# A change to a kernel

A Trainium2 kernel in raw Bass. Each change is traced through the code before it is run; then its result is given, and at the end why.

## The inputs

From the reference program:

~~~python
kernel_name = 'mk_flamingo_gated_d4_seqx_r8_97fbf6'
~~~

The reference program's inputs, by name, type and shape:

~~~text
x: float32 [2, 512, 128]
ctx_1024: float32 [2, 77, 128]
mask_1x1xSxS2_bk1: bool [1, 1, 512, 77]
mask_BxSx1_ik1: int32 [2, 512, 1]
g_xattn: float32 [4]
g_ffn: float32 [4]
L0_xattn_Wq: float32 [128, 128]
L0_xattn_Wk: float32 [128, 128]
L0_xattn_Wv: float32 [128, 128]
L0_xattn_Wp: float32 [128, 128]
L0_xattn_bp: float32 [128]
L0_xattn_lq1: float32 [4]
L0_xattn_lk1: float32 [4]
L0_xattn_lq2: float32 [4]
L0_xattn_lk2: float32 [4]
L0_xattn_subln_w: float32 [8]
L0_ffn_router_w: float32 [128, 8]
L0_ffn_w1: float32 [8, 128, 512]
L0_ffn_w2: float32 [8, 512, 128]
L1_xattn_Wq: float32 [128, 128]
L1_xattn_bq: float32 [128]
L1_xattn_Wk: float32 [128, 128]
L1_xattn_bk: float32 [128]
L1_xattn_Wv: float32 [128, 128]
L1_xattn_bv: float32 [128]
L1_xattn_Wo: float32 [128, 128]
L1_xattn_bo: float32 [128]
L1_ffn_W_r: float32 [128, 128]
L1_ffn_W_k: float32 [128, 128]
L1_ffn_W_v: float32 [128, 128]
L1_ffn_mu_r: float32 [128]
L1_ffn_mu_k: float32 [128]
L2_xattn_Wq: float32 [128, 128]
L2_xattn_bq: float32 [128]
L2_xattn_Wk: float32 [128, 128]
L2_xattn_bk: float32 [128]
L2_xattn_Wv: float32 [128, 128]
L2_xattn_bv: float32 [128]
L2_xattn_Wo: float32 [128, 128]
L2_xattn_bo: float32 [128]
L2_ffn_router_w: float32 [8, 128]
L2_ffn_router_bias: float32 [8]
L2_ffn_sw1: float32 [128, 256]
L2_ffn_sw3: float32 [128, 256]
L2_ffn_sw2: float32 [256, 128]
L2_ffn_ew1: float32 [8, 128, 128]
L2_ffn_ew2: float32 [8, 128, 128]
L3_xattn_Wq: float32 [128, 128]
L3_xattn_bq: float32 [128]
L3_xattn_Wk: float32 [128, 128]
L3_xattn_bk: float32 [128]
L3_xattn_Wv: float32 [128, 128]
L3_xattn_bv: float32 [128]
L3_xattn_Wo: float32 [128, 128]
L3_xattn_bo: float32 [128]
L3_ffn_mosa_router_w: float32 [128, 8]
L3_ffn_mosa_wqkv: float32 [128, 8, 192]
L3_ffn_mosa_wo: float32 [512, 128]
L3_ffn_dense_wqkv: float32 [128, 8, 192]
L3_ffn_dense_wo: float32 [512, 128]
~~~

## The kernel

This version passes the check below. Parts that the changes do not touch are left out, as marked.

~~~python
from contextlib import ExitStack
import numpy as np
import concourse.bass as bass
from concourse import mybir
F32 = mybir.dt.float32
I32 = mybir.dt.int32
U8 = mybir.dt.uint8
ALU = mybir.AluOpType
ACT = mybir.ActivationFunctionType
AX = mybir.AxisListType
D = 128
B = 2
T = 512
N = B * T
NT = N // 128
TB = T // 128
SK = 77
E = 8
CAP = N // E
F = 512
EPS = 1e-5
# ... lines 22 to 25 left out
        dict(layer=2, nsub=2, nh=8, qd=64, mrow=64, scale=8 ** -0.5),
        dict(layer=3, nsub=2, nh=4, qd=64, mrow=64, scale=128 ** -0.5)]
for _c in ATTN:
    _c["rows"] = _c["nh"] * SK
    _c["chunks"] = [(c, min(128, _c["rows"] - c)) for c in range(0, _c["rows"], 128)]
NHD = 8
HP = 64
ROT = 32
SEL = T // 8
def signals(c):
# ... lines 36 to 47 stand in the diff
    at, out = 0, {}
    for name, w in widths:
        out[name] = (at, at + w)
        at += w
    out["_"] = at
    return out
CONST = columns(("ident", 128), ("center", 128), ("tri", 128), ("ones", 128), ("mean", 1),
                ("head8", 16), ("head8mean", 16), ("block8", 128), ("firstw", 64), ("slot0", 64),
# ... lines 56 to 111 left out
def build(nc, A, out):
    with ExitStack() as ctx:
        sems = {}
        def S(name):
            if name not in sems:
                sems[name] = ctx.enter_context(nc.semaphore(name))
            return sems[name]
        def sb(name, shape, dt=F32):
            return ctx.enter_context(nc.sbuf_tensor(name, shape, dt))
        PS = ctx.enter_context(nc.psum_tensor("PS", [128, 8, 512], F32))
# ... lines 122 to 147 left out
        mask3f = sb("mask3", [128, N])
        mask3 = mask3f[:].bitcast(I32)
        def C(name, p=128):
            lo, hi = CONST[name]
            return cst[0:p, lo:hi]
# ... lines 153 to 155 left out
        def V(name, p=128, j=None):
            lo, hi = COLS[name]
            return cols[0:p, lo:hi] if j is None else cols[0:p, lo + j:lo + j + 1]
# ... lines 159 to 161 left out
        ident = C("ident")
        sq = sb("sq", [128, B, T])
        xc = sb("xc", [128, B, T])
        veps = sb("veps", [128, B, TB])
        rstd = sb("rstd", [128, B, TB])
        mhalf = sb("mhalf", [128, 64])
        hp = sb("hp", [128, B, T + 1])
        h = [hp[:, b, 1:T + 1] for b in range(B)]
        tg = sb("tg", [128, 8])
        small = sb("small", [128, 16])
# ... lines 172 to 185 stand in the diff
        G = OT[:].rearrange("p b z t -> p b (z t)")
        qf = OT[:, 0]
        den4 = sb("den4", [32, 4, T])
        den = den4[0:8]
        rec = sb("rec", [128, B, TB, 32])
        att = sb("att", [128, B, T])
        rms = sb("rms", [128, B, 64])
        rmsr = sb("rmsr", [128, B, TB, 16])
        yb = sb("yb", [128, B, T])
        keep = wmoe[:, E * F:E * F + 5 * T].rearrange("p (c t) -> p c t", c=5)
        mbias = sb("mbias", [128, TB, SK])
        sm = wmoe[:, 0:4 * 308].rearrange("p (n k) -> p n k", n=2)
        pool_iota = sb("pool_iota", [128, 1024])
# ... lines 199 to 202 left out
        eo = sb("eo", [128, 2, 128])
        destb = sq[:].rearrange("p b t -> p (b t)")
        gateb = xc[:].rearrange("p b t -> p (b t)")
        kf = sb("kf", [SK, B, 128])
# ... lines 207 to 213 stand in the diff
        GT = [[sq[:, 0, :], sq[:, 1, :], xc[:, 0, :], xc[:, 1, :]], [PT[:, q, :] for q in range(4)]]
        xg = att[:, 0, :]
        sqk = OT[0:64, 0]
        spv = OT[0:64, 1]
        spp = att[0:64, 1, :]
        spo = yb[0:64, 0, :]
        sdiff = yb[0:64, 1, :]
# ... lines 221 to 231 left out
        loads = [[("xT", x[:]), ("const", cst[:])],
# ... lines 233 to 235 left out
                 [("wa2", wa2[:]), ("minus1", keys[64:72, 0:half_]), ("maskr", maskr[:]), ("maskq", maskq[:]),
                  ("mask3", mask3)],
                 [("sw13", sw13[:]), ("sw2", sw2[:]), ("ew1", wlate[:, 0:1024]), ("ew2", wlate[:, 1024:2048])],
                 [("wa3", wa3[:]), ("minus2", keys[64:68, half_:half_ + 16 * SK])],
                 [("const3", cst3[:]), ("wd", wd[:]), ("wod", wod[:]), ("wom", wom[:])],
                 [("wm", wm[:])]]
        lot = {name: n for n, group in enumerate(loads) for name, _ in group}
        @block.sync
        def _(sp):
            for n, group in enumerate(loads):
# ... lines 246 to 251 stand in the diff
                    elif len(shape) == 4:
                        src = src.rearrange("p (a b c) -> p a b c", a=shape[1], b=shape[2])
                    sp.dma_start(dst, src).then_inc(S(f"loaded_{n}"), 16)
            for b in range(B):
                sp.wait_ge(S("x_ready"), 2 * 8 + b + 1 - 2)
                sp.dma_start(out[:, b * T:(b + 1) * T], x[:, b * T:(b + 1) * T]).then_inc(S("stored"), 16)
            sp.wait_ge(S("stored"), 16 * B)
# ... lines 259 to 261 left out
        class Chain:
            def __init__(self, eng, name):
                self.eng, self.name, self.n = eng, name, 0
            def __call__(self, ins):
                self.n += 1
                ins.then_inc(S(self.name), 1)
# ... lines 268 to 270 left out
        def _(pe):
            def mm(o, l, r, start=True, stop=True):
                return nc.tensor.matmul(o, l, r, start=start, stop=stop, skip_group_check=True)
            def layernorm(i):
                for b in range(B):
# ... lines 276 to 279 left out
                    else:
                        pe.wait_ge(S("x_ready"), k - 2)
                    mm(PS[:, 2 * b, :], C("center"), xb[b]).then_inc(S("ln_centered"), 1)
# ... lines 283 to 288 left out
                for b in range(B):
                    k = 2 * i + b + 1
                    pe.wait_ge(S("ln_rstd"), k)
                    for t in range(TB):
                        last = nc.tensor.transpose(PS[:, 2 * b + 1, t * 128:(t + 1) * 128],
                                                   rstd[:, b, t:t + 1].to_broadcast([128, 128]), ident)
                    last.then_inc(S("ln_bcast"), 1)
            def attention(a, i, w, kbias):
                c = ATTN[a]
# ... lines 298 to 304 stand in the diff
                              ctxr[:, :, 0:SK])
                last.then_inc(s_("keys"), 1)
                for b in range(B):
                    if b == 1:
                        pe.wait_ge(s_("v_placed"), before(a, "v_placed") + 1)
                    for j, (c0, m) in enumerate(chunks):
# ... lines 311 to 314 left out
                    last.then_inc(s_("values"), 1)
                layernorm(i)
                pe.wait_ge(s_("k_placed"), before(a, "k_placed") + 1)
                for b in range(B):
                    pe.wait_ge(S("ln_h"), 2 * i + b + 1)
                    if a == 0:
                        mm(PS[:, 4 + b, :], w[:, 0, :], h[b]).then_inc(s_("query"), 1)
                    else:
                        if b == 1:
                            pe.wait_ge(s_("v_placed"), before(a, "v_placed") + 2)
                        for s in range(nsub):
                            mm(PS[0:qd, 4 + 2 * b + s, :], w[:, 0, s * qd:(s + 1) * qd], h[b]).then_inc(s_("query"), 1)
# ... lines 327 to 332 stand in the diff
                        pe.wait_ge(s_("k_built"), before(a, "k_built") + nsub * (b + 1))
                        pe.wait_ge(s_("q_placed"), before(a, "q_placed") + nsub * (b + 1))
                    for t in range(TB):
                        n = TB * u + t
# ... lines 337 to 355 stand in the diff
                    pe.wait_ge(s_("max_placed"), before(a, "max_placed") + u + 1)
                    def pv(j):
                        g = u * nc_ + j
                        m = chunks[j][1]
                        pe.wait_ge(s_("p_masked" if a == 1 else "probs"), before(a, "p_masked" if a == 1 else "probs") + g + 1)
                        if j == 0 and u > 0:
                            pe.wait_ge(s_("o_taken"), before(a, "o_taken") + u)
                        last = mm(PS[0:64 + nh, 6, :], VA[a][0:m, b, s % 2, j, :], PT[0:m, g % 4, :],
                                  start=(j == 0), stop=(j == nc_ - 1))
                        last.then_inc(s_("weighed"), 1)
                    for j, (c0, m) in enumerate(chunks):
# ... lines 367 to 412 stand in the diff
                for b in range(B):
                    pe.wait_ge(S("ln_h"), 2 + b + 1)
                    for t in range(TB):
                        n = b * TB + t
                        nc.tensor.transpose(PS[:, 4 + b, t * 128:(t + 1) * 128], h[b][:, t * 128:(t + 1) * 128], ident)
# ... lines 418 to 421 left out
                mm(PS[:, 7, 0:64], C("ones"), rt[:, 4, :], start=False).then_inc(S("moe_cum"), 1)
# ... lines 423 to 455 left out
                def combine(e):
                    pe.wait_ge(S("moe_eo"), e + 1)
                    pe.wait_ge(S("moe_GT"), e + 1)
                    for k in range(2):
                        last = mm(PS[:, 2 + k, :], eo[:, e % 2, :], G[:, e % 2, k * 512:(k + 1) * 512],
                                  start=(e == 0), stop=(e == E - 1))
                    last.then_inc(S("moe_combined"), 1)
# ... lines 463 to 470 left out
            def linear():
# ... lines 472 to 499 left out
                for b in range(B):
                    pe.wait_ge(S("lin_att"), b + 1)
                    mm(PS[:, 6 + b, :], wa1[:, 3, :], att[:, b, :]).then_inc(S("lin_proj"), 1)
            def rwkv():
                layernorm(3)
                arrived(pe, "wf1")
                for b in range(B):
                    pe.wait_ge(S("mix_in"), 2 * b + 1)
                    mm(PS[:, 4 + 2 * b, :], wf1[:, 0, :], xc[:, b, :]).then_inc(S("mix_up"), 1)
                    pe.wait_ge(S("mix_in"), 2 * b + 2)
                    mm(PS[:, 5 + 2 * b, :], wf1[:, 1, :], sq[:, b, :]).then_inc(S("mix_up"), 1)
                for b in range(B):
                    pe.wait_ge(S("mix_k2"), b + 1)
                    mm(PS[:, 2 * b, :], wf1[:, 2, :], att[:, b, :]).then_inc(S("mix_v"), 1)
            def experts():
# ... lines 515 to 523 left out
                def ups(n):
                    j, b = divmod(n, 2)
                    if n >= 2:
                        pe.wait_ge(S("ex_act"), n - 1)
                        pe.wait_ge(S("ex_prod"), n - 1)
                    if j < 2:
                        mm(PS[:, 2 + n % 2, :], sw13[:, 0, j * 128:(j + 1) * 128], h[b]).then_inc(S("ex_up"), 1)
                        mm(PS[:, 4 + n % 2, :], sw13[:, 1, j * 128:(j + 1) * 128], h[b]).then_inc(S("ex_up"), 1)
# ... lines 532 to 538 stand in the diff
                    pe.wait_ge(S("ex_prod"), n + 1)
                    w = sw2[:, j, :] if j < 2 else ew2[:, j - 2, :]
                    mm(PS[:, b, :], w, PTB[:, n % 4, :], start=(j == 0), stop=(j == 9)).then_inc(S("ex_down"), 1)
                ups(0)
                for n in range(1, 21):
# ... lines 544 to 553 left out
            def final_layer():
# ... lines 555 to 570 left out
                pe.wait_ge(S("pool_set"), POOL_SET["last"])
# ... lines 572 to 587 left out
                def maxima(u):
                    pe.wait_ge(S("d_max"), u + 1)
                    if u > 1:
                        pe.wait_ge(S("d_rec"), u - 1)
                    for t in range(TB):
                        last = nc.tensor.transpose(PS[0:1, 7, t * 128:(t + 1) * 128], mxd[:, u % 2, t:t + 1], ident)
                    last.then_inc(S("d_max_row"), 1)
                def dens(u):
                    pe.wait_ge(S("d_taken"), u + 1)
                    pe.wait_ge(S("d_max_placed"), min(u + 2, 16))
                    for t in range(TB):
                        last = mm(PS[:, 7, t:t + 1], denr[0:1, u % 2, t * 128:(t + 1) * 128], C("ones", 1)[:, 0:1])
                    last.then_inc(S("d_dens"), 1)
                def shifted(u, k):
# ... lines 602 to 730 left out
        def _(act):
            A_ = nc.scalar.activation
            def layernorm(i):
                for b in range(B):
                    act.wait_ge(S("ln_centered"), 2 * i + b + 1)
                    A_(sq[:, b, :], PS[:, 2 * b, :], ACT.Square).then_inc(S("ln_act"), 1)
                    nc.scalar.copy(xc[:, b, :], PS[:, 2 * b, :]).then_inc(S("ln_act"), 1)
            def attention(a, i, kbias, obias, kfunc, qbias):
                c = ATTN[a]
                nsub, nh, qd, mr = c["nsub"], c["nh"], c["qd"], c["mrow"]
                s_ = lambda n: S("at_" + n)
                act.wait_ge(s_("keys"), before(a, "keys") + 1)
                for s in range(nsub):
                    src = PS[0:qd, 4 + s // 2, (s % 2) * 154:(s % 2) * 154 + 154]
                    dst = kT[0:qd, s, :]
                    if a > 0:
                        last = A_(dst, src, kfunc, bias=V(kbias, qd, s))
                    else:
# ... lines 749 to 754 stand in the diff
                            act.wait_ge(s_("query"), before(a, "query") + b + 1)
                            nc.scalar.copy(QA[0:qd, b, s, :],
                                           PS[s * qd:(s + 1) * qd, 4 + b, :]).then_inc(s_("q_placed"), 1)
                        else:
                            act.wait_ge(s_("query"), before(a, "query") + nsub * b + s + 1)
                            A_(QA[0:qd, b, s, :], PS[0:qd, 4 + 2 * b + s, :], ACT.Identity,
# ... lines 761 to 769 stand in the diff
                        if g >= 4:
# ... lines 771 to 782 stand in the diff
                    act.wait_ge(S("moe_logits"), b + 1)
                    nc.scalar.copy(htok[:, b * TB:(b + 1) * TB, :],
                                   PS[:, 4 + b, :].rearrange("p (t f) -> p t f", t=TB)).then_inc(S("moe_htok"), 1)
                act.wait_ge(S("moe_diff"), 1)
                A_(rt[:, 2, :], rt[:, 1, :], ACT.Exp).then_inc(S("moe_exp"), 1)
                act.wait_ge(S("moe_slots"), 1)
                for k in range(2):
                    nc.scalar.copy(destb[:, k * 512:(k + 1) * 512], PS[:, 4 + k, :]).then_inc(S("moe_bcopied"), 1)
                act.wait_ge(S("moe_slots"), 2)
                for k in range(2):
                    nc.scalar.copy(gateb[:, k * 512:(k + 1) * 512], PS[:, 6 + k, :]).then_inc(S("moe_bcopied"), 1)
                for e in range(E):
# ... lines 795 to 797 left out
                    A_(hid[:, e % 2, :], PS[:, 4 + e % 2, :], ACT.Gelu_apprx_tanh).then_inc(S("moe_gelu"), 1)
            def linear():
                layernorm(2)
                for b in range(B):
                    act.wait_ge(S("lin_num"), b + 1)
                    nc.scalar.copy(yb[:, b, :], PS[:, 2 * b, :]).then_inc(S("lin_numc"), 1)
                for b in range(B):
                    act.wait_ge(S("lin_proj"), b + 1)
                    act.wait_ge(S("lin_att"), b + 1)
                    A_(yb[:, b, :], PS[:, 6 + b, :], ACT.Identity, bias=V("bo1")).then_inc(S("lin_y"), 1)
            def rwkv():
                layernorm(3)
                for b in range(B):
                    act.wait_ge(S("mix_up"), 2 * b + 1)
                    A_(yb[:, b, :], PS[:, 4 + 2 * b, :], ACT.Sigmoid).then_inc(S("mix_act"), 1)
                    act.wait_ge(S("mix_up"), 2 * b + 2)
                    A_(PTB[:, b, :], PS[:, 5 + 2 * b, :], ACT.Relu).then_inc(S("mix_act"), 1)
            def experts():
                layernorm(5)
                act.wait_ge(S("ex_logits"), 1)
                A_(rt[:, 0, :], PS[:, 6, 0:64], ACT.Sigmoid).then_inc(S("ex_sig"), 1)
                for n in range(20):
# ... lines 820 to 826 stand in the diff
                        act.wait_ge(S("ex_prod"), n - 3)
                    A_(PTB[:, 4 + n % 4, :], PS[:, 2 + n % 2, :],
                       ACT.Silu if n < 4 else ACT.Gelu).then_inc(S("ex_act"), 1)
            def final_layer():
                layernorm(7)
                act.wait_ge(S("sp_cleared"), 1)
                for b in range(B):
                    act.wait_ge(S("sp_router"), b + 1)
                    nc.scalar.copy(wk[32 * b:32 * b + 8, :], PS[0:8, 4 + b, :]).then_inc(S("sp_work"), 1)
# ... lines 836 to 853 left out
                for u in range(NU):
                    r, z = divmod(u, 2)
                    act.wait_ge(S("d_max_row"), u + 1)
                    nc.scalar.copy(QK[64:65, r % 2, z, :], PS[0:1, 7, :]).then_inc(S("d_max_placed"), 1)
                    for k in range(4):
# ... lines 859 to 862 left out
                        A_(PTB[:, g % 8, k * 128:512], PS[:, 4 + g % 2, k * 128:512], ACT.Exp,
                           scale=HP ** -0.5).then_inc(S("d_probs"), 1)
                        if k == 0 and z == 0 and r + 1 < NU // 2:
                            pair(r + 1)
                for b in range(B):
# ... lines 868 to 870 left out
                    nc.scalar.copy(xg, PS[:, 2, :]).then_inc(S("sp_x"), 1)
                    for q in range(4):
                        act.wait_ge(S("sp_turned"), 4 * b + q + 1)
                        nc.scalar.copy(GT[b][q], PS[:, 4 + q % 2, :]).then_inc(S("sp_GT"), 1)
# ... lines 875 to 877 left out
                    for j in range(2):
                        nc.scalar.copy(sqk[:, j, :], PS[64 * j:64 * j + 64, 0, :]).then_inc(S("sp_qk_placed"), 1)
# ... lines 880 to 882 left out
                    nc.scalar.copy(spv[:, 0, :], PS[0:64, 3, :]).then_inc(S("sp_v_placed"), 1)
                    if b:
                        act.wait_ge(S("sp_factor"), b)
                    A_(sps[:, 0, :], PS[0:64, 4, 0:8], ACT.Sigmoid).then_inc(S("sp_gate"), 1)
                    act.wait_ge(S("sp_diff"), b + 1)
                    A_(spp, sdiff, ACT.Exp, scale=HP ** -0.5).then_inc(S("sp_p"), 1)
                    act.wait_ge(S("sp_pT"), b + 1)
                    nc.scalar.copy(spv[:, 1, :], PS[0:64, 2, :]).then_inc(S("sp_pT_placed"), 1)
                    act.wait_ge(S("sp_o"), b + 1)
                    nc.scalar.copy(spo, PS[0:64, 3, :]).then_inc(S("sp_o_placed"), 1)
            arrived(act, "cols")
            A_(tg[:], V("g"), ACT.Tanh).then_inc(S("gates"), 1)
            act.wait_ge(S("lam_dots"), 2)
            A_(small[:, 2:4], small[:, 0:2], ACT.Exp).then_inc(S("gates"), 1)
# ... lines 897 to 905 left out
        def _(dve):
            link = Chain(dve, "dve_own")
            v = nc.vector
            def layernorm(i):
                for b in range(B):
                    dve.wait_ge(S("ln_var"), 2 * i + b + 1)
                    v.tensor_scalar(veps[:, b, :], PS[:, 2 * b + 1, 0:TB], EPS, None, ALU.add).then_inc(S("ln_veps"), 1)
                for b in range(B):
# ... lines 914 to 916 left out
                    v.tensor_tensor(h[b], xc[:, b, :], PS[:, 2 * b + 1, :], ALU.mult).then_inc(S("ln_h"), 1)
            def widen(dst, src, width):
                n = src.shape[2]
                return v.tensor_copy(dst.rearrange("p (t n w) -> p t n w", t=TB, n=n),
                                     src.unsqueeze(3).to_broadcast([128, TB, n, width]))
            def residual(b, gate):
                v.scalar_tensor_tensor(xb[b], yb[:, b, :], tg[:, gate:gate + 1], xb[b], ALU.mult,
                                       ALU.add).then_inc(S("x_ready"), 1)
            def attention(a, i, layer):
                c = ATTN[a]
                nsub, nh, qd = c["nsub"], c["nh"], c["qd"]
                chunks = c["chunks"]
# ... lines 929 to 931 left out
                for b in range(B):
                    dve.wait_ge(s_("values"), before(a, "values") + b + 1)
# ... lines 934 to 942 left out
                    last.then_inc(s_("v_placed"), 1)
                layernorm(i)
                units = [(b, s) for b in range(B) for s in range(nsub)]
                def maxima(u):
                    b, s = units[u]
                    for t in range(TB):
                        n = TB * u + t
                        dve.wait_ge(s_("scores"), before(a, "scores") + n + 1)
                        nb = c["rows"] // 308
                        src = PS[:, 2 * (n % 2):2 * (n % 2) + nb, 0:308].rearrange("p j (h k) -> p j h k", k=SK)
                        if a == 1:
                            dst = sm[:, n % 2, :].rearrange("p (j h k) -> p j h k", j=2, k=SK)
                            for j in range(2):
                                ins = v.tensor_tensor(dst[:, j], src[:, j],
                                                      mbias[:, t, :].unsqueeze(1).to_broadcast([128, 4, SK]), ALU.add)
                            link(ins)
                            src = dst
# ... lines 960 to 1009 stand in the diff
                link(v.tensor_tensor(v3(tmp), v3(vals), m.unsqueeze(2).to_broadcast([128, 8, 8]), ALU.is_equal))
                link(v.tensor_tensor(tmp, tmp, C("firstw"), ALU.mult))
                link(v.tensor_reduce(m, v3(tmp), AX.X, ALU.max))
                link(v.tensor_tensor(v3(out_), v3(tmp), m.unsqueeze(2).to_broadcast([128, 8, 8]), ALU.is_equal))
            v3 = lambda t: t.rearrange("p (t e) -> p t e", e=8)
            def moe():
# ... lines 1016 to 1023 left out
                for t in range(1, NT):
                    ins = v.tensor_tensor(rt[:, 4, t * 8:t * 8 + 8], rt[:, 4, t * 8 - 8:t * 8], rt[:, 3, t * 8 - 8:t * 8],
# ... lines 1026 to 1028 left out
                ins.then_inc(S("moe_prefix"), 1)
# ... lines 1030 to 1040 left out
                dve.wait_ge(S("pool_set"), POOL_SET["iota"])
# ... lines 1042 to 1061 left out
            def linear():
# ... lines 1063 to 1066 left out
                v.tensor_copy(vs[:], PS[0:SK, 4, 256:512].rearrange("p (b f) -> p b f", b=B)).then_inc(S("lin_kf"), 1)
# ... lines 1068 to 1071 left out
                v.tensor_tensor(ksh[:], PS[:, 5, 256:288].rearrange("p (b f) -> p b f", b=B),
                                C("head8").unsqueeze(1).to_broadcast([128, B, 16]), ALU.mult).then_inc(S("lin_kvm"), 1)
                for b in range(B):
                    dve.wait_ge(S("lin_q"), b + 1)
                    link(v.tensor_scalar(qf[:, b, :], PS[:, 6 + b, :], V("bq1"), 8 ** -0.5, ALU.add, ALU.mult))
                    v.tensor_scalar(qf[:, b, :], qf[:, b, :], 0.0, 1e-6, ALU.max, ALU.add).then_inc(S("lin_qf"), 1)
                for b in range(B):
# ... lines 1079 to 1081 left out
                    widen(xc[:, b, :], rmsr[:, b, :, :], 8).then_inc(S("lin_rec"), 1)
                for b in range(B):
                    dve.wait_ge(S("lin_bcast"), b + 1)
                    dve.wait_ge(S("lin_numc"), b + 1)
                    v.tensor_tensor(att[:, b, :], yb[:, b, :], PS[:, 2 * b + 1, :], ALU.mult).then_inc(S("lin_att"), 1)
# ... lines 1087 to 1089 left out
            def rwkv():
                layernorm(3)
                for b in range(B):
                    dve.wait_ge(S("ln_h"), 2 * 3 + b + 1)
                    for mu, dst in ((0, xc), (1, sq)):
                        link(v.tensor_scalar(dst[:, b, :], hp[:, b, 0:T], small[:, 6 + mu:7 + mu], None, ALU.mult))
                        v.scalar_tensor_tensor(dst[:, b, :], h[b], V("mur" if mu == 0 else "muk"), dst[:, b, :],
                                               ALU.mult, ALU.add).then_inc(S("mix_in"), 1)
# ... lines 1098 to 1137 left out
            def final_layer():
# ... lines 1139 to 1147 left out
                def maxima(u):
                    dve.wait_ge(S("d_scores"), u + 1)
                    link(v.tensor_tensor(PS[:, 0:4, 384:512], PS[:, 0:4, 384:512],
                                         C3("causal").unsqueeze(1).to_broadcast([128, 4, 128]), ALU.add))
                    for t in range(TB):
                        ins = v.tensor_reduce(mxd[:, u % 2, t:t + 1], PS[:, t, (3 - t) * 128:512], AX.X, ALU.max)
                    ins.then_inc(S("d_max"), 1)
# ... lines 1155 to 1202 left out
                for t in range(1, TB):
                    ins = v.tensor_tensor(selT[:, 1, t * 16:t * 16 + 16], selT[:, 1, t * 16 - 16:t * 16],
# ... lines 1205 to 1207 left out
                ins.then_inc(S("sp_prefix"), 1)
# ... lines 1209 to 1219 left out
                for b in range(B):
# ... lines 1221 to 1230 left out
                    v.tensor_tensor(sqk[0:32, :, :], sqk[0:32, :, :], trig[:, 2:4, :], ALU.add).then_inc(S("sp_roped"), 1)
# ... lines 1232 to 1246 left out
                    for z in range(2):
                        ins = v.tensor_tensor(
# ... lines 1249 to 1252 left out
                    ins.then_inc(S("sp_zs"), 1)
                    for q in range(4):
# ... lines 1255 to 1257 left out
                        widen(wide[:, n % 2, :], recd[:, b, :, 2 * q:2 * q + 2], 64).then_inc(S("d_wide"), 1)
# ... lines 1259 to 1262 left out
                    v.scalar_tensor_tensor(xb[b], PS[:, 6 + b, :], tg[:, 7:8], xb[b], ALU.mult,
                                           ALU.add).then_inc(S("x_ready"), 1)
            arrived(dve, "cols", "const")
            link(v.tensor_tensor(small[:, 8:12], V("lq1"), V("lk1"), ALU.mult))
            v.tensor_reduce(small[:, 0:1], small[:, 8:12], AX.X, ALU.add).then_inc(S("lam_dots"), 1)
            dve.wait_ge(S("lam_dots"), 1)
            link(v.tensor_tensor(small[:, 8:12], V("lq2"), V("lk2"), ALU.mult))
            v.tensor_reduce(small[:, 1:2], small[:, 8:12], AX.X, ALU.add).then_inc(S("lam_dots"), 1)
# ... lines 1271 to 1281 left out
            dve.wait_ge(S("pool_set"), POOL_SET["keep"])
            attention(1, 4, 2)
            experts()
            dve.wait_ge(S("pool_set"), POOL_SET["mask3"])
# ... lines 1286 to 1288 left out
        def _(pool):
            g = nc.gpsimd
            def layernorm(i):
                for b in range(B):
                    pool.wait_ge(S("ln_veps"), 2 * i + b + 1)
# ... lines 1294 to 1304 stand in the diff
                        g.tensor_tensor(KA[a][0:qd, b, s, :].rearrange("p (n k) -> p n k", k=SK),
                                        kT[0:qd, s, b * SK:(b + 1) * SK].unsqueeze(1).to_broadcast([qd, nh, SK]),
                                        km.unsqueeze(2).to_broadcast([qd, nh, SK]), ALU.mult).then_inc(s_("k_built"), 1)
                layernorm(i)
                if a == 0:
                    for b in range(B):
                        pool.wait_ge(s_("rms_eps"), before(a, "rms_eps") + b + 1)
                        g.tensor_tensor(rmsr[:, b, :, :], rms[:, b, :].rearrange("p (t n) -> p t n", t=TB),
                                        mhalf[:].rearrange("p (t n) -> p t n", t=TB), ALU.pow).then_inc(s_("rms_r"), 1)
            def final_layer():
                layernorm(7)
                g.memset(VD[:, :, :, 64:65], 1.0).then_inc(S("pool_set"), 1)
                pool.wait_ge(S("pool_set"), POOL_SET["last"] - 1)
                g.memset(QK[64:65, :, 2:4, :], -1.0).then_inc(S("pool_set"), 1)
                for r in range(B * NHD // 2):
                    pool.wait_ge(S("d_raw"), 4 * (r + 1))
                    g.tensor_tensor(QK[0:32, r % 2, :, :], QK[0:32, r % 2, :, :],
                                    C3("ropec", 0, 32).unsqueeze(1).to_broadcast([32, 4, T]),
                                    ALU.mult).then_inc(S("d_roped"), 1)
                    pool.wait_ge(S("d_roped"), 2 * r + 1)
# ... lines 1325 to 1333 stand in the diff
                    for z in range(2):
                        last = g.tensor_copy(VA[a][:, b, z, :, 64:64 + nh], C(one).rearrange("p (c n) -> p c n", n=nh))
                        last.then_inc(S("pool_set"), 1)
            attention(0, 0)
            g.iota(pool_iota[:], [[1, 1024]], base=0, channel_multiplier=0,
                   allow_small_or_imprecise_dtypes=True).then_inc(S("pool_set"), 1)
# ... lines 1340 to 1342 left out
            g.tensor_scalar(keep, maskr[:], -1.0, 1.0, ALU.mult, ALU.add).then_inc(S("pool_set"), 1)
            g.tensor_scalar(mbias[:], maskq[:], NEG, None, ALU.mult).then_inc(S("pool_set"), 1)
            g.tensor_copy(mask3f[:], mask3).then_inc(S("pool_set"), 1)
# ... lines 1346 to 1351 left out
def layout(i):
    f = np.float32
    A = {}
# ... lines 1355 to 1402 left out
    A["mask3"] = np.tile(i["mask_BxSx1_ik1"].reshape(1, N), (128, 1))
    A.update(constants())
    return {k_: np.ascontiguousarray(a) for k_, a in A.items()}
def kernel(**inputs):
# ... lines 1407 to 1410 left out
    A = {k: nc.dram_tensor(k + "_dram", a.shape, mybir.dt.from_np(a.dtype), kind="ExternalInput").ap()
# ... lines 1412 to 1417 left out
~~~

## The check

Each version is built for the chip and then run in the instruction-level simulator with its race detector on. The run must end, and the outputs must be finite and agree with the reference within bounds. A version can fail by a data race, a semaphore race, a deadlock, NaN or inf, wrong values, a read of memory that it has not written, or a refusal by the build. The simulator fills memory that was never written with NaN and refuses most reads of bytes that still belong to an earlier tile. The race detector takes semaphore waits and drains, with what follows from them, as order. Queue order serves between TensorE's matmuls and transposes, except in the row-tile case below; on another engine it does not order a compute instruction's write after an earlier compute instruction's read, whatever the distance. It also counts as data races, when nothing orders them, two engines on one PSUM bank and 32-partition quadrant, reads included; two matmuls from different row tiles of one tiling mode into one bank and quadrant; and two Pool instructions in which different Q7 cores both read or both write the same 16 partitions, the cores being counted from each operand's start partition. A wait on an engine's compute instruction covers its earlier compute instructions. Most reads of SBUF or PSUM bytes last written under another tensor's name are refused, padding included.

## Change 1, to the kernel above

~~~diff
--- before.py
+++ after.py
@@ -36,12 +36,12 @@
     units = B * c["nsub"]
     parts = units * len(c["chunks"])
     first = B if c["layer"] == 0 else 0
-    return dict(keys=1, k_placed=1, values=B, v_placed=B, query=B if c["layer"] == 0 else units, q_placed=units,
+    return dict(q_zeroed=1, keys=1, k_placed=1, values=B, v_placed=B, query=B if c["layer"] == 0 else units, q_placed=units,
                 k_built=units, scores=units * TB, max_taken=units * TB, max_rows=units, max_placed=units,
                 shifted=parts, probs=parts, weighed=parts, p_masked=parts if c["layer"] == 2 else 0, o_taken=units,
-                dens=B, recs=B, rec_bcast=B, att_raw=first, att_sq=first, rms_ms=first, rms_eps=first, rms_r=first,
+                dens=B, recs=B, rec_bcast=B * c["nsub"] // 2, normed=first, att_raw=first, att_sq=first, rms_ms=first, rms_eps=first, rms_r=first,
                 rms_wide=first, rms_bcast=first, att_done=B, projected=B, y_placed=B)
-POOL_SET = dict(ones=10, iota=11, keep=13, mask3=14, last=16)
+POOL_SET = dict(ones=11, iota=12, keep=14, mask3=15, last=18)
 def before(a, name):
     return sum(signals(c)[name] for c in ATTN[:a])
 def columns(*widths):
@@ -172,14 +172,14 @@
         kT = sb("kT", [64, 4, B * SK])
         keys = sb("keys", [128, 8 * 8 * SK])
         half_ = 4 * 8 * SK
-        KA = [keys[0:40, :].rearrange("p (b s k) -> p b s k", b=B, s=4),
-              keys[0:72, 0:half_].rearrange("p (b s k) -> p b s k", b=B, s=2),
-              keys[0:68, half_:half_ + 4 * 4 * SK].rearrange("p (b s k) -> p b s k", b=B, s=2)]
+        KA = [keys[:, :].rearrange("p (b s k) -> p b s k", b=B, s=4),
+              keys[:, 0:half_].rearrange("p (b s k) -> p b s k", b=B, s=2),
+              keys[:, half_:half_ + 4 * 4 * SK].rearrange("p (b s k) -> p b s k", b=B, s=2)]
         VD = keys[:, 0:B * TB * NHD * 65].rearrange("p (n h d) -> p n h d", n=NT, h=NHD)
         va8 = sb("va8", [128, B, 2, 5, 72])
         VA = [va8, va8, sb("va16", [128, B, 2, 3, 68])]
         PTB = sb("PTB", [128, 8, T])
-        QA = PTB[0:72].rearrange("p (b s) t -> p b s t", b=B)
+        QA = PTB[:].rearrange("p (b s) t -> p b s t", b=B)
         mx = sb("mx", [128, B, 4, TB, 8])
         PT = sb("PT", [128, 4, T])
         OT = sb("OT", [128, B, 2, T])
@@ -207,7 +207,7 @@
         vs = sb("vs", [SK, B, 128])
         kvm = sb("kvm", [128, B, 128])
         ksh = sb("ksh", [128, B, 16])
-        combT = pool_iota[0:8, :]
+        combT = pool_iota
         rt = sb("rt", [128, 10, 64])
         QK = wmoe[0:65, 0:8 * T].rearrange("p (r j t) -> p r j t", r=2, j=4)
         AVT = wmoe[:, 8 * T:16 * T].rearrange("p (b n t) -> p b n t", b=B, n=4)
@@ -246,6 +246,8 @@
                 if n == lot["wm"]:
                     sp.wait_ge(S("x_ready"), 2 * 6)
                 for name, dst in group:
+                    if name == "minus0":
+                        sp.wait_ge(S("pool_set"), 1)
                     shape, src = dst.shape, A[name]
                     if len(shape) == 3:
                         src = src.rearrange("p (a b) -> p a b", a=shape[1])
@@ -298,7 +300,6 @@
                 nsub, nh, qd, mr = c["nsub"], c["nh"], c["qd"], c["mrow"]
                 chunks = c["chunks"]
                 s_ = lambda n: S("at_" + n)
-                K = mr + nh
                 arrived(pe, *(["ctx", "wa0"] if a == 0 else [f"wa{c['layer']}"]))
                 for s in range(nsub):
                     last = mm(PS[0:qd, 4 + s // 2, (s % 2) * 154:(s % 2) * 154 + 154], w[:, 1, s * qd:(s + 1) * qd],
@@ -327,6 +328,7 @@
                 units = [(b, s) for b in range(B) for s in range(nsub)]
                 arrived(pe, f"minus{a}")
                 pe.wait_ge(S("pool_set"), POOL_SET["ones"])
+                pe.wait_ge(s_("q_zeroed"), before(a, "q_zeroed") + 1)
                 def scores(u):
                     b, s = units[u]
                     if s == 0:
@@ -337,19 +339,24 @@
                         if n >= 2:
                             pe.wait_ge(s_("max_taken"), before(a, "max_taken") + n - 1)
                         for j in range(c["rows"] // 308):
-                            last = mm(PS[:, 2 * (n % 2) + j, 0:308], QA[0:qd, b, s, t * 128:(t + 1) * 128],
-                                      KA[a][0:qd, b, s, j * 308:(j + 1) * 308])
+                            last = mm(PS[:, 2 * (n % 2) + j, 0:308], QA[:, b, s, t * 128:(t + 1) * 128],
+                                      KA[a][:, b, s, j * 308:(j + 1) * 308])
                         last.then_inc(s_("scores"), 1)
                 def maxima(u):
                     b, s = units[u]
                     pe.wait_ge(s_("max_taken"), before(a, "max_taken") + TB * (u + 1))
                     if u == 0:
                         pe.wait_ge(s_("q_placed"), before(a, "q_placed") + nsub * B)
-                    elif s == 0:
-                        pe.wait_ge(s_("att_done"), before(a, "att_done") + b)
+                    for name, n in cleared(u):
+                        pe.wait_ge(s_(name), before(a, name) + n)
                     for t in range(TB):
                         last = nc.tensor.transpose(PS[0:nh, 7, t * 128:(t + 1) * 128], mx[:, b, s, t, 0:nh], ident)
                     last.then_inc(s_("max_rows"), 1)
+                def cleared(u):
+                    if u in (0, 1) or u <= nsub:
+                        return []
+                    return {(0, 5): [("recs", 1)], (0, 6): [("rms_eps", 1)], (0, 7): [("y_placed", 1)],
+                            (1, 3): [("recs", 1)], (2, 3): [("recs", 1)]}[a, u]
                 def weigh(u):
                     b, s = units[u]
                     nc_ = len(chunks)
@@ -367,46 +374,78 @@
                         g = u * nc_ + j
                         if g >= 2:
                             pe.wait_ge(s_("probs"), before(a, "probs") + g - 1)
-                        mm(PS[0:m, 4 + g % 2, :], KA[a][0:K, b, s, c0:c0 + m],
-                           QA[0:K, b, s, :]).then_inc(s_("shifted"), 1)
+                        mm(PS[0:m, 4 + g % 2, :], KA[a][:, b, s, c0:c0 + m],
+                           QA[:, b, s, :]).then_inc(s_("shifted"), 1)
                         if j >= 1:
                             pv(j - 1)
+                        if j == 2 and u + 1 < len(units):
+                            maxima(u + 1)
+                        elif j >= 1:
+                            step()
                     pv(nc_ - 1)
-                def tail(b):
+                    if nc_ == 3:
+                        step()
+                def dens(b):
                     pe.wait_ge(s_("o_taken"), before(a, "o_taken") + nsub * (b + 1))
+                    pe.wait_ge(s_("max_placed"), before(a, "max_placed") + min(nsub * (b + 1) + 1, len(units)))
                     for t in range(TB):
                         for s in range(nsub):
                             at = t * 32 + s * nh
                             last = nc.tensor.transpose(PS[:, 7, at:at + nh], den[0:nh, s, t * 128:(t + 1) * 128],
                                                        ident[0:nh, 0:nh])
                     last.then_inc(s_("dens"), 1)
-                    pe.wait_ge(s_("recs"), before(a, "recs") + b + 1)
-                    for z in range(nsub // 2):
-                        for t in range(TB):
-                            last = nc.tensor.transpose(PS[:, 7 - z, t * 128:(t + 1) * 128],
-                                                       xc[:, z, t * 128:(t + 1) * 128], ident)
+                def spread(b, z):
+                    if z == 0:
+                        pe.wait_ge(s_("recs"), before(a, "recs") + b + 1)
+                    else:
+                        pe.wait_ge(s_("normed"), before(a, "normed") + b + 1)
+                    if z == 0:
+                        pe.wait_ge(s_("max_placed"), before(a, "max_placed") + placed(b))
+                    for t in range(TB):
+                        last = nc.tensor.transpose(PS[:, 7, t * 128:(t + 1) * 128],
+                                                   xc[:, z, t * 128:(t + 1) * 128], ident)
                     last.then_inc(s_("rec_bcast"), 1)
+                def placed(b):
+                    return min(unit[0] + 1, len(units))
+                def mean_squares(b):
+                    pe.wait_ge(s_("att_sq"), before(a, "att_sq") + b + 1)
+                    for t in range(TB):
+                        last = mm(PS[:, 7, t * 16:(t + 1) * 16], sq[:, b, t * 128:(t + 1) * 128], C("head8mean"))
+                    last.then_inc(s_("rms_ms"), 1)
+                def rms_spread(b):
+                    pe.wait_ge(s_("rms_wide"), before(a, "rms_wide") + b + 1)
+                    pe.wait_ge(s_("max_placed"), before(a, "max_placed") + placed(b))
+                    for t in range(TB):
+                        last = nc.tensor.transpose(PS[:, 7, t * 128:(t + 1) * 128],
+                                                   xc[:, 0, t * 128:(t + 1) * 128], ident)
+                    last.then_inc(s_("rms_bcast"), 1)
+                def project(b):
+                    pe.wait_ge(s_("att_done"), before(a, "att_done") + b + 1)
+                    mm(PS[:, 7, :], w[:, 3, :], att[:, b, :]).then_inc(s_("projected"), 1)
+                def ending(b):
+                    yield lambda: dens(b)
+                    yield lambda: spread(b, 0)
                     if a == 0:
-                        pe.wait_ge(s_("att_sq"), before(a, "att_sq") + b + 1)
-                        for t in range(TB):
-                            last = mm(PS[:, 6, t * 16:(t + 1) * 16], sq[:, b, t * 128:(t + 1) * 128], C("head8mean"))
-                        last.then_inc(s_("rms_ms"), 1)
-                        pe.wait_ge(s_("rms_wide"), before(a, "rms_wide") + b + 1)
-                        for t in range(TB):
-                            last = nc.tensor.transpose(PS[:, 7, t * 128:(t + 1) * 128],
-                                                       xc[:, 0, t * 128:(t + 1) * 128], ident)
-                        last.then_inc(s_("rms_bcast"), 1)
-                    pe.wait_ge(s_("att_done"), before(a, "att_done") + b + 1)
-                    mm(PS[:, 6, :], w[:, 3, :], att[:, b, :]).then_inc(s_("projected"), 1)
-                    pe.wait_ge(s_("y_placed"), before(a, "y_placed") + b + 1)
+                        yield lambda: spread(b, 1)
+                        yield lambda: mean_squares(b)
+                        yield lambda: rms_spread(b)
+                    yield lambda: project(b)
+                todo, unit = [], [0]
+                def step():
+                    if todo:
+                        todo.pop(0)()
                 scores(0)
+                maxima(0)
                 for u in range(len(units)):
                     if u + 1 < len(units):
                         scores(u + 1)
-                    maxima(u)
+                    unit[0] = u + 1
                     weigh(u)
                     if units[u][1] == nsub - 1:
-                        tail(units[u][0])
+                        todo += ending(units[u][0])
+                while todo:
+                    step()
+                pe.wait_ge(s_("y_placed"), before(a, "y_placed") + B)
             def moe():
                 layernorm(1)
                 arrived(pe, "rw0")
@@ -532,7 +571,7 @@
                     else:
                         e = j - 2
                         mm(PS[:, 2 + n % 2, :], ew1[:, e, :], h[b]).then_inc(S("ex_up"), 1)
-                        mm(PS[:, 4 + n % 2, :], C("ident", 8)[:, e:e + 1].to_broadcast([8, 128]),
+                        mm(PS[:, 4 + n % 2, :], ident[:, e:e + 1].to_broadcast([128, 128]),
                            combT[:, b * T:(b + 1) * T]).then_inc(S("ex_up"), 1)
                 def downs(n):
                     j, b = divmod(n, 2)
@@ -749,6 +788,7 @@
                         last = nc.scalar.copy(dst, src)
                 last.then_inc(s_("k_placed"), 1)
                 layernorm(i)
+                act.wait_ge(s_("q_zeroed"), before(a, "q_zeroed") + 1)
                 for b in range(B):
                     for s in range(nsub):
                         if a == 0:
@@ -761,9 +801,23 @@
                                bias=V(qbias, qd, s)).then_inc(s_("q_placed"), 1)
                 units = [(b, s) for b in range(B) for s in range(nsub)]
                 chunks = c["chunks"]
-                for u, (b, s) in enumerate(units):
+                def place(u):
+                    b, s = units[u]
                     act.wait_ge(s_("max_rows"), before(a, "max_rows") + u + 1)
                     nc.scalar.copy(QA[mr:mr + nh, b, s, :], PS[0:nh, 7, :]).then_inc(s_("max_placed"), 1)
+                def square(b):
+                    act.wait_ge(s_("att_raw"), before(a, "att_raw") + b + 1)
+                    A_(sq[:, b, :], att[:, b, :], ACT.Square).then_inc(s_("att_sq"), 1)
+                def project(b):
+                    act.wait_ge(s_("projected"), before(a, "projected") + b + 1)
+                    A_(yb[:, b, :], PS[:, 7, :], ACT.Identity, bias=V(obias)).then_inc(s_("y_placed"), 1)
+                todo = []
+                def step():
+                    if todo:
+                        todo.pop(0)()
+                nothing = lambda: None
+                place(0)
+                for u, (b, s) in enumerate(units):
                     for j, (c0, m) in enumerate(chunks):
                         g = u * len(chunks) + j
                         act.wait_ge(s_("shifted"), before(a, "shifted") + g + 1)
@@ -771,12 +825,19 @@
                             act.wait_ge(s_("weighed"), before(a, "weighed") + g - 3)
                         A_(PT[0:m, g % 4, :], PS[0:m, 4 + g % 2, :], ACT.Exp,
                            scale=c["scale"]).then_inc(s_("probs"), 1)
+                        if j == 2 and u + 1 < len(units):
+                            place(u + 1)
+                        elif j >= 1:
+                            step()
+                    if len(chunks) == 3:
+                        step()
                     if s == nsub - 1:
                         if a == 0:
-                            act.wait_ge(s_("att_raw"), before(a, "att_raw") + b + 1)
-                            A_(sq[:, b, :], att[:, b, :], ACT.Square).then_inc(s_("att_sq"), 1)
-                        act.wait_ge(s_("projected"), before(a, "projected") + b + 1)
-                        A_(yb[:, b, :], PS[:, 6, :], ACT.Identity, bias=V(obias)).then_inc(s_("y_placed"), 1)
+                            todo += [nothing, nothing, lambda b=b: square(b), nothing, nothing, lambda b=b: project(b)]
+                        else:
+                            todo += [nothing, nothing, lambda b=b: project(b)]
+                while todo:
+                    step()
             def moe():
                 layernorm(1)
                 for b in range(B):
@@ -820,7 +881,7 @@
                     if n == 4:
                         act.wait_ge(S("ex_combT"), 1)
                         for k in range(2):
-                            last = nc.scalar.copy(combT[:, k * 512:(k + 1) * 512], PS[0:8, 6 + k, :])
+                            last = nc.scalar.copy(combT[0:8, k * 512:(k + 1) * 512], PS[0:8, 6 + k, :])
                         last.then_inc(S("ex_combT_placed"), 1)
                     act.wait_ge(S("ex_up"), 2 * n + 1)
                     if n >= 4:
@@ -960,50 +1021,69 @@
                         v.tensor_reduce(mx[:, b, s, t, 0:nh].rearrange("p (j h) -> p j h", h=4), src, AX.X, ALU.max).then_inc(s_("max_taken"), 1)
                 def take(u):
                     b, s = units[u]
-                    if a == 1:
-                        for j, (c0, m) in enumerate(chunks):
+                    for j, (c0, m) in enumerate(chunks):
+                        if a == 1:
                             g = u * len(chunks) + j
                             dve.wait_ge(s_("probs"), before(a, "probs") + g + 1)
                             v.scalar_tensor_tensor(PT[0:m, g % 4, :], PT[0:m, g % 4, :], BIG, keep[0:m, j, :],
                                                    ALU.min, ALU.mult).then_inc(s_("p_masked"), 1)
+                        if j >= 1 and not (j == 2 and u + 1 < len(units)):
+                            step()
+                    if len(chunks) == 3:
+                        step()
                     dve.wait_ge(s_("weighed"), before(a, "weighed") + len(chunks) * (u + 1))
                     z = s % 2
                     v.tensor_copy(OT[64 * z:64 * z + 64, b, s // 2, :], PS[0:64, 6, :])
                     v.tensor_copy(den[0:nh, s, :], PS[64:64 + nh, 6, :]).then_inc(s_("o_taken"), 1)
-                def tail(b):
+                def reciprocals(b):
                     dve.wait_ge(s_("dens"), before(a, "dens") + b + 1)
                     link(v.reciprocal(rec[:, b, :, 0:nsub * nh],
                                       PS[:, 7, 0:128].rearrange("p (t n) -> p t n", t=TB)[:, :, 0:nsub * nh]))
                     for z in range(nsub // 2):
                         ins = widen(xc[:, z, :], rec[:, b, :, 2 * z * nh:2 * (z + 1) * nh], 64 // nh)
                     ins.then_inc(s_("recs"), 1)
-                    dve.wait_ge(s_("rec_bcast"), before(a, "rec_bcast") + b + 1)
+                def normalise(b):
+                    dve.wait_ge(s_("rec_bcast"), before(a, "rec_bcast") + nsub // 2 * b + 1)
                     if a == 0:
-                        link(v.tensor_tensor(OT[:, b, 0, :], OT[:, b, 0, :], PS[:, 7, :], ALU.mult))
-                        link(v.tensor_tensor(OT[:, b, 1, :], OT[:, b, 1, :], PS[:, 6, :], ALU.mult))
-                        ins = v.scalar_tensor_tensor(att[:, b, :], OT[:, b, 1, :], small[:, 4:5], OT[:, b, 0, :],
-                                                     ALU.mult, ALU.add)
-                        ins.then_inc(s_("att_raw"), 1)
-                        dve.wait_ge(s_("rms_ms"), before(a, "rms_ms") + b + 1)
-                        v.tensor_scalar(rms[:, b, :], PS[:, 6, 0:64], EPS, None, ALU.add).then_inc(s_("rms_eps"), 1)
-                        dve.wait_ge(s_("rms_r"), before(a, "rms_r") + b + 1)
-                        widen(xc[:, 0, :], rmsr[:, b, :, :], 8).then_inc(s_("rms_wide"), 1)
-                        dve.wait_ge(s_("rms_bcast"), before(a, "rms_bcast") + b + 1)
-                        v.scalar_tensor_tensor(att[:, b, :], att[:, b, :], small[:, 5:6], PS[:, 7, :], ALU.mult,
-                                               ALU.mult).then_inc(s_("att_done"), 1)
+                        v.tensor_tensor(OT[:, b, 0, :], OT[:, b, 0, :], PS[:, 7, :], ALU.mult).then_inc(s_("normed"), 1)
+                        dve.wait_ge(s_("normed"), before(a, "normed") + b + 1)
                     else:
                         v.tensor_tensor(att[:, b, :], OT[:, b, 0, :], PS[:, 7, :], ALU.mult).then_inc(s_("att_done"), 1)
+                def combine(b):
+                    dve.wait_ge(s_("rec_bcast"), before(a, "rec_bcast") + 2 * b + 2)
+                    link(v.tensor_tensor(OT[:, b, 1, :], OT[:, b, 1, :], PS[:, 7, :], ALU.mult))
+                    v.scalar_tensor_tensor(att[:, b, :], OT[:, b, 1, :], small[:, 4:5], OT[:, b, 0, :],
+                                           ALU.mult, ALU.add).then_inc(s_("att_raw"), 1)
+                def root(b):
+                    dve.wait_ge(s_("rms_ms"), before(a, "rms_ms") + b + 1)
+                    v.tensor_scalar(rms[:, b, :], PS[:, 7, 0:64], EPS, None, ALU.add).then_inc(s_("rms_eps"), 1)
+                    dve.wait_ge(s_("rms_r"), before(a, "rms_r") + b + 1)
+                    widen(xc[:, 0, :], rmsr[:, b, :, :], 8).then_inc(s_("rms_wide"), 1)
+                def scale(b):
+                    dve.wait_ge(s_("rms_bcast"), before(a, "rms_bcast") + b + 1)
+                    v.scalar_tensor_tensor(att[:, b, :], att[:, b, :], small[:, 5:6], PS[:, 7, :], ALU.mult,
+                                           ALU.mult).then_inc(s_("att_done"), 1)
+                def add(b):
                     dve.wait_ge(s_("y_placed"), before(a, "y_placed") + b + 1)
                     if a == 2:
                         link(v.tensor_tensor(yb[:, b, :], yb[:, b, :], mask3f[:, b * T:(b + 1) * T], ALU.mult))
                     residual(b, layer)
+                todo = []
+                def step():
+                    if todo:
+                        todo.pop(0)()
                 maxima(0)
-                for u in range(len(units)):
+                for u, (b, s) in enumerate(units):
                     if u + 1 < len(units):
                         maxima(u + 1)
                     take(u)
-                    if units[u][1] == nsub - 1:
-                        tail(units[u][0])
+                    if s == nsub - 1:
+                        if a == 0:
+                            todo += [lambda f=f, b=b: f(b) for f in (reciprocals, normalise, combine, root, scale, add)]
+                        else:
+                            todo += [lambda f=f, b=b: f(b) for f in (reciprocals, normalise, add)]
+                while todo:
+                    step()
             def first_max(vals, out_, tmp, m):
                 v3 = lambda t: t.rearrange("p (t e) -> p t e", e=8)
                 link(v.tensor_reduce(m, v3(vals), AX.X, ALU.max))
@@ -1294,11 +1374,12 @@
                     g.tensor_tensor(rstd[:, b, :], veps[:, b, :], mhalf[:, 0:TB], ALU.pow).then_inc(S("ln_rstd"), 1)
             def attention(a, i):
                 c = ATTN[a]
-                nsub, nh, qd = c["nsub"], c["nh"], c["qd"]
+                nsub, nh, qd, mr = c["nsub"], c["nh"], c["qd"], c["mrow"]
                 s_ = lambda n: S("at_" + n)
                 pool.wait_ge(s_("k_placed"), before(a, "k_placed") + 1)
                 if a == 1:
                     arrived(pool, "minus1")
+                g.memset(QA if a == 0 else QA[mr:128, :, 0:nsub], 0.0).then_inc(s_("q_zeroed"), 1)
                 km = C({0: "kmask4", 1: "kmask8", 2: "kmask16"}[a], qd)
                 for b in range(B):
                     for s in range(nsub):
@@ -1325,9 +1406,10 @@
                     pool.wait_ge(S("d_swap"), 4 * (r + 1))
                     g.tensor_tensor(QK[0:32, r % 2, :, :], QK[0:32, r % 2, :, :], den4[:],
                                     ALU.add).then_inc(S("d_roped"), 1)
+            g.memset(keys[:, :], 0.0).then_inc(S("pool_set"), 1)
             g.memset(mhalf[:], -0.5).then_inc(S("pool_set"), 1)
             g.memset(hp[:, :, 0:1], 0.0).then_inc(S("pool_set"), 1)
-            pool.wait_ge(S("pool_set"), 2)
+            pool.wait_ge(S("pool_set"), 3)
             arrived(pool, "const")
             for a, one, nh in ((0, "vone8", 8), (2, "vone16", 4)):
                 for b in range(B):
~~~

### Trace

1. Inventory in the diff's order.
- `signals`: adds `q_zeroed=1` and `normed=first`; `rec_bcast` becomes `B * nsub // 2`. `POOL_SET` moves: ones 10→11, iota 11→12, keep 13→14, mask3 14→15, last 16→18.
- `KA`, `QA`: views widened to 128 partitions of `keys` and `PTB`.
- `combT`: now all of `pool_iota`.
- SP: a wait on `pool_set` >= 1 before the `minus0` load.
- PE attention: waits on `q_zeroed`; score and shifted matmuls contract over 128 rows; tails split into steps, all on bank 7; `maxima(u+1)` moves into `weigh(u)`.
- PE experts: `ident` column over 128 rows against `combT`.
- ACT: `q_zeroed` wait, `place`, `square`, `project`, steps.
- ACT experts: copy into `combT[0:8, ...]`.
- DVE: tail split into six or three steps.
- Pool: memset of QA per attention; memset of `keys` at the start; wait 2→3.

2. Signal counts. For a=0, nsub=4 gives `rec_bcast` 2*4//2 = 4: `spread(b,0)` and `spread(b,1)` for two b. The DVE waits on 2b+1 in `normalise` and 2b+2 in `combine`. For nsub=2 it gives 2, one spread per b, and the wait is b+1. `normed` has two increments, at a=0 only. These agree.

3. Pool counts, by hand. The new `g.memset(keys[:, :], 0.0)` makes 1, `mhalf` 2, `hp` 3. `pool.wait_ge(S("pool_set"), 3)` matches. The loops over two a, two b and two z add 8, giving 11 = ones. Iota gives 12, `keep` 13, `mbias` 14 = keep, and the `mask3f` copy 15 = mask3. In `final_layer`, the `VD` memset gives 16. The next line is `pool.wait_ge(S("pool_set"), POOL_SET["last"] - 1)`, which is now >= 17. The increment that would make 17 is the `QK` memset behind this wait on the same queue.

4. Is the old arithmetic the same? Before, mask3=14, VD 15, wait 16-1=15, QK 16: exact with the printed increments. The diff adds one increment to `pool_set`, yet `last` rises by two. Lines 1340 to 1342 and 1346 to 1351 are left out, but they are unchanged, and the old constants leave no unprinted increment among the exact counts. The Pool queue therefore stops at 16 of 17 in the last layer, and PE's wait on 18 stops too. That is a hang late in the run. Whether anything is met earlier remains open.

5. Zeroing of `keys` against the loads. The memset writes 128 rows and 4928 columns. SP waits for it before `minus0`. `minus1` and `minus2` are in groups behind that on the same SP queue: the groups with `wa2` and `wa3` are printed after the left-out ones, where `minus0` must stand. SP's wait precedes their issue, so memset against DMA is ordered.

6. Who else touches the widened rows? During attention 0, PE reads
`KA[a][:, b, s, j * 308:(j + 1) * 308]`
with `KA[0] = keys[:, :]`. For b=0, s=0, j=0 that is partitions 0 to 127, columns 0 to 307. The old view was `keys[0:40, :]`. The loads `("minus1", keys[64:72, 0:half_])` and `("minus2", keys[64:68, half_:half_ + 16 * SK])` write rows 64 to 71, columns 0 to 2463, and rows 64 to 67, columns 2464 to 3695. Both now lie inside what attention 0 reads; before, rows 0 to 39 were disjoint from them.

7. Are those DMAs held back until attention 0 ends, or awaited by it? The SP loop goes from `for n, group in enumerate(loads):` straight into diff line 246, `if n == lot["wm"]:`. That wait concerns only the last group. Inside the group, the only wait is for `minus0`. So `minus1` and `minus2` are issued with no regard to PE. On PE, attention 0 waits for `ctx`, `wa0`, `arrived(pe, f"minus{a}")` = `minus0`, `pool_set` 11 and `q_zeroed`. The first two groups' waits sit on their own `loaded_n` semaphores and do not cover the later group. Pool's `arrived(pool, "minus1")` is under `if a == 1`. Pool's `keep`, which needs `maskr` from that group, comes after `attention(0, 0)`.

8. Could another chain order it? `k_built` comes from Pool, which at a=0 waits for `k_placed` only. `q_placed` comes from ACT, which waits for `query` and `q_zeroed`. Neither has seen the `wa2` group. Issue order on SP says nothing either: the Trainium skill's DMA page states that only the completion semaphore gives order, and nothing orders DMAs across the engines. The write of keys rows 64 to 71 and the matmul's read of them are unordered. The value is harmless, because QA rows 64 and up are zeroed at a=0, but the detector counts accesses and not products.

9. Does the shifted matmul share this? Yes: `KA[a][:, b, s, c0:c0 + m]` reads 128 rows of the same columns. At b=1, columns from 2464 meet `minus2` likewise.

10. QA zeroing. `g.memset(QA ...)` at a=0 writes all of `PTB`; ACT waits on `q_zeroed` before `q_placed`. For a=1 the memset covers rows 64 to 127 of slots 0, 1, 4 and 5, and rows 0 to 63 are written by ACT. `PTB` earlier holds `rwkv` data; Pool's `k_placed` wait follows PE's keys matmul. The mixing lines are left out, so this is not decided. Start partitions 32 and 64 match the existing writes.

11. `keys` contents at a=1. Rows 0 to 63 are rewritten by Pool, 64 to 71 are `minus1`, 72 to 127 are zero. QA rows 64 to 71 hold zero in the scores matmul unless the maxima are placed, and `scores(u+1)` reads a unit not yet placed. The values hold.

12. `combT`. Rows 8 to 127 keep finite iota values under the same tensor name, and `ident[:, e:e+1]` for e up to 7 is zero there, so the sum is unchanged.

13. Bank 7 order. At u=5 for a=0, `maxima(5)` is called in `weigh(4)` at j=2, after one step (`dens(0)`) at j=1, and `cleared` gives `recs` 1: the DVE has then read the dens. The next step is `spread(0,0)`, held for `max_placed` of unit 5 by `placed`, with `unit[0]` = 5 giving 6. `maxima(6)` follows `spread(0,1)` and `mean_squares(0)` and waits for `rms_eps` 1, which follows the earlier reads. `maxima(7)` follows `project(0)` and waits for `y_placed` 1. This closes on those waits.

14. Weighing. Two faults stand. The unordered pair of `minus1`/`minus2` DMA writes and attention 0's 128-row reads of `keys` belongs to the first layer. The `pool_set` wait for 17 belongs to the last layer and is certain once reached. The race should be met first; if the detector somehow saw an order there, the hang would follow. The forecast is a data race.

Verdict before the run: it fails with a data race (chance of passing: 3 in 100).

### Result

The version failed with a data race.

~~~text
RaceCondition: Single-core race (core 0)
READ(keys) without proper synchronization with prior op WRITE(keys) that updates loaded_4 to 32, but this READ only waited on loaded_4 >= 0. The prior op is SDMA packets on HWDGE queue of SP (qSPDynamicHW) engines 0,1,2,3,4,5,6,7 (#13 on engine 0).
Prior Instruction I-66 :  SP DMACopy out=[dt.float32@keys_set+315392:[[4928, 8], [1, 2464]]] in=[dt.float32@minus1_dram_set:[[2464, 8], [1, 2464]]] queue=qSPDynamicHW mode=Copy oob_is_err=True cce_op=AluOpType.bypass single_packet=False ant_dge_precooked=True  update:S[loaded_4]+=16
Current Instruction I-138 :  PE Matmult wait:S[at_q_placed]>=4 out=[dt.float32@PS_set:[[4096, 128], [1, 308]]] in=[dt.float32@keys_set:[[4928, 128], [1, 308]], dt.float32@PTB_set:[[4096, 128], [1, 128]]] start_tensor_calc=True stop_tensor_calc=True tile_size=(128, 128) tile_position=(0, 0) 
~~~

## Trying a fix

Steps 6 to 8 found it: I-66 is the `minus1` load, `loaded_4` to 32; I-138 is `scores(0)`. PE must await `minus1` and `minus2`. Step 4's `last` needs 17. Pool's memset from row 64 uses other cores than layernorm's `rstd` pow, so it needs a wait on `q_zeroed`.

~~~diff
--- before.py
+++ after.py
@@ -42,5 +42,5 @@
                 dens=B, recs=B, rec_bcast=B * c["nsub"] // 2, normed=first, att_raw=first, att_sq=first, rms_ms=first, rms_eps=first, rms_r=first,
                 rms_wide=first, rms_bcast=first, att_done=B, projected=B, y_placed=B)
-POOL_SET = dict(ones=11, iota=12, keep=14, mask3=15, last=18)
+POOL_SET = dict(ones=11, iota=12, keep=14, mask3=15, last=17)
 def before(a, name):
     return sum(signals(c)[name] for c in ATTN[:a])
@@ -327,5 +327,5 @@
                             mm(PS[0:qd, 4 + 2 * b + s, :], w[:, 0, s * qd:(s + 1) * qd], h[b]).then_inc(s_("query"), 1)
                 units = [(b, s) for b in range(B) for s in range(nsub)]
-                arrived(pe, f"minus{a}")
+                arrived(pe, "minus0", "minus1", "minus2")
                 pe.wait_ge(S("pool_set"), POOL_SET["ones"])
                 pe.wait_ge(s_("q_zeroed"), before(a, "q_zeroed") + 1)
@@ -1381,4 +1381,5 @@
                     arrived(pool, "minus1")
                 g.memset(QA if a == 0 else QA[mr:128, :, 0:nsub], 0.0).then_inc(s_("q_zeroed"), 1)
+                pool.wait_ge(s_("q_zeroed"), before(a, "q_zeroed") + 1)
                 km = C({0: "kmask4", 1: "kmask8", 2: "kmask16"}[a], qd)
                 for b in range(B):
~~~

Both loads land before any 128-row read of `keys`, and no printed SP wait before them depends on attention 0, so no cycle is seen. The last layer's Pool wait becomes 16, met by the `VD` memset. The wait on `q_zeroed` follows its own increment and cannot hang. The remaining risk lies in left-out lines: the mixing layer's use of `PTB` and any further use of `keys` or `pool_iota`. A pass is likelier than not. Chance of passing: 80 in 100.

The patched version passed the check.

The run confirms that the patched version passes in the simulator; it was not run on a chip. The patch cures the race: attention 0 now reads rows 64 to 71 of `keys` after both loads have landed. It gives up the overlap of those loads with attention 0's scores. Views of 64 rows for a=0 would be disjoint from both loads, but give up the full contraction. No run tested `last=17` or the `q_zeroed` wait alone.

## Why change 1 failed

The check's rule decides it: a write and a read of the same memory with no order between them fail, whatever the values. The Trainium skill's DMA page agrees that the completion semaphore is the order available. Before the change, disjoint rows protected these lines: `keys[0:40, :]` never met rows 64 to 71.

On a chip the products would be unharmed: QA rows 64 up are zero at a=0 and ordered by `q_zeroed`, and the bytes are zeros or mask constants, whose finiteness rests on left-out lines. Not run on a chip.

The trace in hindsight. The forecast was right. Steps 6 to 8 decided it, and they hold. Recounts hold: 8*8*77 = 4928 columns, half 2464, `minus2` to column 3695. The result confirms the `minus1` pair; the `minus2` pair in step 9 was not reported, and the patched version awaits both loads.

Step 14's count of two faults is short by one. At a=1 and a=2 the memset of `QA[mr:128, :, 0:nsub]` starts at partition 64, so Q7 core 0 writes partitions 64 to 79, while the `pow` of Pool's `layernorm` writes all of `rstd` from partition 0, where core 4 takes them. No printed wait puts the memset before that `pow`, and the check counts such a pair as a data race. Behind the memset, step 10 looked only at ACT's order. The patched version's wait on `q_zeroed` orders the two. The failing run stopped before this pair, so it is read from the code and not shown.

The fault in steps 3 and 4 likewise stands in the printed code but was not reached: the `VD` memset brings `pool_set` to 16 while `last` minus 1 asks for 17. The count of 16 rests on the left-out lines 1346 to 1351 adding no increment. In the patched version that wait is 16. Step 5 placed `minus0` by left-out load lines, and step 10 left the earlier `PTB` use open; the patched version passed with both as they were.

To carry over. When an operand's range is widened, list every write to the new bytes of that buffer, and check that waits or drains order each one before or after the new reads, even where the other operand is zero there.
